# Register-indexed operands on the Scalar and Tensor engines: an index table, two short loops before stage A, and one more constant

A Trainium2 kernel in raw Bass, reviewed for correctness before it was run.

## The reference

~~~python
import numpy as np
import jax
import jax.numpy as jnp
def _softmax(x, axis=-1):
    return jax.nn.softmax(x, axis=axis)
def _gelu(x):
    return jax.nn.gelu(x, approximate=True)
def _silu(x):
    return jax.nn.silu(x)
def _sigmoid(x):
    return jax.nn.sigmoid(x)
def _layernorm(x, axis=-1, eps=1e-05):
    m = jnp.mean(x, axis=axis, keepdims=True)
    v = jnp.var(x, axis=axis, keepdims=True)
    return (x - m) / jnp.sqrt(v + eps)
def _scatter_add(tgt, idx, src, axis=0):
    return tgt.at[idx].add(src)
def _segment_sum(src, seg, n):
    return jax.ops.segment_sum(src, seg, n)
kernel_name = 'mk_flamingo_gated_d2_seqx_r8_33f818'
def setup_inputs(seed: int=0):
    np.random.seed(seed)
    _w = jnp.asarray
    def _rec_inputs():
        import jax
        import jax.numpy as jnp
        _rk = jax.random.key(seed)
        x = -0.0005207 + 1.001 * jax.random.normal(jax.random.fold_in(_rk, 1), (64, 64, 128), jnp.float32)
        _lenS = 64 - jax.random.randint(jax.random.fold_in(_rk, 7), (64,), 0, max(1, 64 // 4) + 1, jnp.int32)
        _lenS2 = 64 - jax.random.randint(jax.random.fold_in(_rk, 8), (64,), 0, max(1, 64 // 4) + 1, jnp.int32)
        _ctx_1024P = jax.random.normal(jax.random.fold_in(_rk, 11), (64, 16, 128), jnp.float32)
        _ctx_1024c = jax.random.dirichlet(jax.random.fold_in(_rk, 511), 0.3 * jnp.ones((16,), jnp.float32), (64, 64))
        _ctx_1024t = jnp.einsum('bsk,bkd->bsd', _ctx_1024c, _ctx_1024P)
        _ctx_1024t = _ctx_1024t * jax.lax.rsqrt(jnp.mean(jnp.square(_ctx_1024t)) + 1e-12) * 0.953939
        ctx_1024 = -0.000514642 + 1.00011 * (_ctx_1024t + 0.3 * jax.random.normal(jax.random.fold_in(_rk, 611), (64, 64, 128), jnp.float32))
        _g = jax.random.normal(jax.random.fold_in(_rk, 9001), (2, 2), jnp.float32)
        _g = jnp.sign(_g) * jnp.maximum(jnp.abs(_g), 1.0) + (_g == 0) * 1.0
        g_xattn = _g[0]
        g_ffn = _g[1]
        return (x, ctx_1024, g_xattn, g_ffn)
    x, ctx_1024, g_xattn, g_ffn = _rec_inputs()
    def _L0_xattn_setup():
        import jax, jax.numpy as jnp
        import numpy as np
        D_MODEL = 128
        FFN = 512
        E = 8
        K = 2
        B, S = (4, 64)
        key = jax.random.key(seed)
        ks = jax.random.split(key, 8)
        scale_in = 1.0 / np.sqrt(D_MODEL)
        scale_ffn = 1.0 / np.sqrt(FFN)
        return {'x': jax.random.normal(ks[0], (B, S, D_MODEL), jnp.float32), 'context': jax.random.normal(ks[1], (B, S, D_MODEL), jnp.float32), 'Wg': jax.random.normal(ks[2], (D_MODEL, E), jnp.float32) * scale_in, 'bg': jnp.zeros((E,), jnp.float32), 'W1': jax.random.normal(ks[3], (E, D_MODEL, FFN), jnp.float32) * scale_in, 'b1': jnp.zeros((E, FFN), jnp.float32), 'W2': jax.random.normal(ks[4], (E, FFN, D_MODEL), jnp.float32) * scale_ffn, 'b2': jnp.zeros((E, D_MODEL), jnp.float32)}
    _L0_xattn_all = _L0_xattn_setup()
    _L0_xattn_in = {k: v for k, v in _L0_xattn_all.items() if k in ('Wg', 'bg', 'W1', 'b1', 'W2', 'b2')}
    del _L0_xattn_all
    def _L0_ffn_setup():
        import jax, jax.numpy as jnp
        import numpy as np
        E = 32
        H = 128
        I = 64
        G = 8
        TKG = 4
        TOPK = 8
        NSH = 2
        SCALE = 2.5
        key = jax.random.key(seed)
        ks = jax.random.split(key, 10)
        s = 0.02
        return {'hidden_states': jax.random.normal(ks[0], (2, 128, H), jnp.float32), 'gate_w': jax.random.normal(ks[1], (E, H), jnp.float32) * s, 'gate_bias': jax.random.normal(ks[2], (E,), jnp.float32) * s, 'w_gate': jax.random.normal(ks[3], (E, I, H), jnp.float32) * s, 'w_up': jax.random.normal(ks[4], (E, I, H), jnp.float32) * s, 'w_down': jax.random.normal(ks[5], (E, H, I), jnp.float32) * s, 'sh_gate': jax.random.normal(ks[6], (I * NSH, H), jnp.float32) * s, 'sh_up': jax.random.normal(ks[7], (I * NSH, H), jnp.float32) * s, 'sh_down': jax.random.normal(ks[8], (H, I * NSH), jnp.float32) * s}
    _L0_ffn_all = _L0_ffn_setup()
    _L0_ffn_in = {k: v for k, v in _L0_ffn_all.items() if k in ('gate_w', 'gate_bias', 'w_gate', 'w_up', 'w_down', 'sh_gate', 'sh_up', 'sh_down')}
    del _L0_ffn_all
    def _L1_xattn_setup():
        import jax, jax.numpy as jnp
        import numpy as np
        D_MODEL = 128
        N_HEADS = 16
        D_K = D_MODEL // N_HEADS
        key = jax.random.key(seed)
        ks = jax.random.split(key, 11)
        B, L, S = (2, 256, 256)
        scale = 1.0 / np.sqrt(D_MODEL)
        return {'x_q': jax.random.normal(ks[0], (B, L, D_MODEL), jnp.float32), 'x_k': jax.random.normal(ks[1], (B, S, D_MODEL), jnp.float32), 'x_v': jax.random.normal(ks[2], (B, S, D_MODEL), jnp.float32), 'W_Q': jax.random.normal(ks[3], (D_MODEL, D_MODEL), jnp.float32) * scale, 'b_Q': jax.random.normal(ks[4], (D_MODEL,), jnp.float32) * 0.01, 'W_K': jax.random.normal(ks[5], (D_MODEL, D_MODEL), jnp.float32) * scale, 'b_K': jax.random.normal(ks[6], (D_MODEL,), jnp.float32) * 0.01, 'W_V': jax.random.normal(ks[7], (D_MODEL, D_MODEL), jnp.float32) * scale, 'b_V': jax.random.normal(ks[8], (D_MODEL,), jnp.float32) * 0.01, 'W_O': jax.random.normal(ks[9], (D_MODEL, D_MODEL), jnp.float32) * scale, 'b_O': jax.random.normal(ks[10], (D_MODEL,), jnp.float32) * 0.01}
    _L1_xattn_all = _L1_xattn_setup()
    _L1_xattn_in = {k: v for k, v in _L1_xattn_all.items() if k in ('W_Q', 'b_Q', 'W_K', 'b_K', 'W_V', 'b_V', 'W_O', 'b_O')}
    del _L1_xattn_all
    def _L1_ffn_setup():
        import jax, jax.numpy as jnp
        import numpy as np
        EMB = 128
        FF = 4 * EMB
        def _ternary(w):
            scale = jnp.maximum(jnp.mean(jnp.abs(w)), 1e-08)
            w_t = jnp.clip(jnp.round(w / scale), -1.0, 1.0)
            return w + jax.lax.stop_gradient(w_t - w)
        key = jax.random.key(seed)
        kx, k1, k2, kb1, kb2 = jax.random.split(key, 5)
        x = jax.random.normal(kx, (4, 256, EMB), dtype=jnp.float32)
        lim1 = 1.0 / np.sqrt(EMB)
        lim2 = 1.0 / np.sqrt(FF)
        W1 = jax.random.uniform(k1, (FF, EMB), jnp.float32, -lim1, lim1)
        b1 = jax.random.uniform(kb1, (FF,), jnp.float32, -lim1, lim1)
        W2 = jax.random.uniform(k2, (EMB, FF), jnp.float32, -lim2, lim2)
        b2 = jax.random.uniform(kb2, (EMB,), jnp.float32, -lim2, lim2)
        return {'x': x, 'W1': W1, 'b1': b1, 'W2': W2, 'b2': b2}
    _L1_ffn_all = _L1_ffn_setup()
    _L1_ffn_in = {k: v for k, v in _L1_ffn_all.items() if k in ('W1', 'b1', 'W2', 'b2')}
    del _L1_ffn_all
    return {'x': x, 'ctx_1024': ctx_1024, 'g_xattn': g_xattn, 'g_ffn': g_ffn, 'L0_xattn_Wg': _L0_xattn_in['Wg'], 'L0_xattn_bg': _L0_xattn_in['bg'], 'L0_xattn_W1': _L0_xattn_in['W1'], 'L0_xattn_b1': _L0_xattn_in['b1'], 'L0_xattn_W2': _L0_xattn_in['W2'], 'L0_xattn_b2': _L0_xattn_in['b2'], 'L0_ffn_gate_w': _L0_ffn_in['gate_w'], 'L0_ffn_gate_bias': _L0_ffn_in['gate_bias'], 'L0_ffn_w_gate': _L0_ffn_in['w_gate'], 'L0_ffn_w_up': _L0_ffn_in['w_up'], 'L0_ffn_w_down': _L0_ffn_in['w_down'], 'L0_ffn_sh_gate': _L0_ffn_in['sh_gate'], 'L0_ffn_sh_up': _L0_ffn_in['sh_up'], 'L0_ffn_sh_down': _L0_ffn_in['sh_down'], 'L1_xattn_W_Q': _L1_xattn_in['W_Q'], 'L1_xattn_b_Q': _L1_xattn_in['b_Q'], 'L1_xattn_W_K': _L1_xattn_in['W_K'], 'L1_xattn_b_K': _L1_xattn_in['b_K'], 'L1_xattn_W_V': _L1_xattn_in['W_V'], 'L1_xattn_b_V': _L1_xattn_in['b_V'], 'L1_xattn_W_O': _L1_xattn_in['W_O'], 'L1_xattn_b_O': _L1_xattn_in['b_O'], 'L1_ffn_W1': _L1_ffn_in['W1'], 'L1_ffn_b1': _L1_ffn_in['b1'], 'L1_ffn_W2': _L1_ffn_in['W2'], 'L1_ffn_b2': _L1_ffn_in['b2']}
def reference(x, ctx_1024, g_xattn, g_ffn, L0_xattn_Wg, L0_xattn_bg, L0_xattn_W1, L0_xattn_b1, L0_xattn_W2, L0_xattn_b2, L0_ffn_gate_w, L0_ffn_gate_bias, L0_ffn_w_gate, L0_ffn_w_up, L0_ffn_w_down, L0_ffn_sh_gate, L0_ffn_sh_up, L0_ffn_sh_down, L1_xattn_W_Q, L1_xattn_b_Q, L1_xattn_W_K, L1_xattn_b_K, L1_xattn_W_V, L1_xattn_b_V, L1_xattn_W_O, L1_xattn_b_O, L1_ffn_W1, L1_ffn_b1, L1_ffn_W2, L1_ffn_b2):
    import jax
    import jax.numpy as jnp
    def _L0_xattn_ref(x, context, Wg, bg, W1, b1, W2, b2):
        import jax, jax.numpy as jnp
        import numpy as np
        D_MODEL = 128
        FFN = 512
        E = 8
        K = 2
        B, S = (4, 64)
        logits = jnp.einsum('bsd,de->bse', context, Wg) + bg
        scores_topk, idx_topk = jax.lax.top_k(logits, K)
        weights = jax.nn.softmax(scores_topk, axis=-1)
        combine = jnp.sum(jax.nn.one_hot(idx_topk, E, dtype=weights.dtype) * weights[..., None], axis=-2)
        h = jax.nn.relu(jnp.einsum('bsd,edf->bsef', x, W1) + b1)
        y = jnp.einsum('bsef,efd->bsed', h, W2) + b2
        out = jnp.einsum('bsed,bse->bsd', y, combine)
        return out
    def _L0_ffn_ref(hidden_states, gate_w, gate_bias, w_gate, w_up, w_down, sh_gate, sh_up, sh_down):
        import jax, jax.numpy as jnp
        import numpy as np
        E = 32
        H = 128
        I = 64
        G = 8
        TKG = 4
        TOPK = 8
        NSH = 2
        SCALE = 2.5
        B, S, Hd = hidden_states.shape
        h = hidden_states.reshape(-1, Hd)
        logits = h.astype(jnp.float32) @ gate_w.T
        scores = jax.nn.sigmoid(logits)
        sc = scores + gate_bias
        grp = sc.reshape(-1, G, E // G)
        group_scores = jax.lax.top_k(grp, 2)[0].sum(-1)
        gidx = jax.lax.top_k(group_scores, TKG)[1]
        gmask = jnp.sum(jax.nn.one_hot(gidx, G, dtype=sc.dtype), axis=1)
        smask = jnp.repeat(gmask, E // G, axis=1)
        masked = jnp.where(smask > 0, sc, jnp.zeros_like(sc))
        tki = jax.lax.top_k(masked, TOPK)[1]
        tkw = jnp.take_along_axis(scores, tki, axis=1)
        tkw = tkw / (tkw.sum(-1, keepdims=True) + 1e-20)
        tkw = tkw * SCALE
        combine = (jax.nn.one_hot(tki, E, dtype=tkw.dtype) * tkw[..., None]).sum(1)
        g = jax.nn.silu(jnp.einsum('th,eih->tei', h, w_gate))
        u = jnp.einsum('th,eih->tei', h, w_up)
        routed = jnp.einsum('tei,ehi->th', g * u * combine[:, :, None], w_down)
        sg = jax.nn.silu(h @ sh_gate.T)
        shared = sg * (h @ sh_up.T) @ sh_down.T
        return (routed + shared).reshape(B, S, Hd)
    def _L1_xattn_ref(x_q, x_k, x_v, W_Q, b_Q, W_K, b_K, W_V, b_V, W_O, b_O):
        import jax, jax.numpy as jnp
        import numpy as np
        D_MODEL = 128
        N_HEADS = 16
        D_K = D_MODEL // N_HEADS
        B, L, _ = x_q.shape
        S = x_k.shape[1]
        H, dk = (N_HEADS, D_K)
        Q = (x_q @ W_Q + b_Q).reshape(B, L, H, dk).transpose(0, 2, 1, 3)
        K = (x_k @ W_K + b_K).reshape(B, S, H, dk).transpose(0, 2, 1, 3)
        V = (x_v @ W_V + b_V).reshape(B, S, H, dk).transpose(0, 2, 1, 3)
        scores = jnp.einsum('bhld,bhsd->bhls', Q, K) / jnp.sqrt(jnp.float32(dk))
        attn = jax.nn.softmax(scores, axis=-1)
        ctx = jnp.einsum('bhls,bhsd->bhld', attn, V)
        ctx = ctx.transpose(0, 2, 1, 3).reshape(B, L, H * dk)
        out = ctx @ W_O + b_O
        return out
    def _L1_ffn_ref(x, W1, b1, W2, b2):
        import jax, jax.numpy as jnp
        import numpy as np
        EMB = 128
        FF = 4 * EMB
        def _ternary(w):
            scale = jnp.maximum(jnp.mean(jnp.abs(w)), 1e-08)
            w_t = jnp.clip(jnp.round(w / scale), -1.0, 1.0)
            return w + jax.lax.stop_gradient(w_t - w)
        h = jnp.einsum('bsd,fd->bsf', x, _ternary(W1)) + b1
        h = jax.nn.gelu(h, approximate=False)
        out = jnp.einsum('bsf,df->bsd', h, _ternary(W2)) + b2
        return out
    x = x + jnp.tanh(g_xattn[0]) * _L0_xattn_ref(_layernorm(x, axis=-1), ctx_1024, L0_xattn_Wg, L0_xattn_bg, L0_xattn_W1, L0_xattn_b1, L0_xattn_W2, L0_xattn_b2)
    x = x + jnp.tanh(g_ffn[0]) * _L0_ffn_ref(_layernorm(x, axis=-1), L0_ffn_gate_w, L0_ffn_gate_bias, L0_ffn_w_gate, L0_ffn_w_up, L0_ffn_w_down, L0_ffn_sh_gate, L0_ffn_sh_up, L0_ffn_sh_down)
    x = x + jnp.tanh(g_xattn[1]) * _L1_xattn_ref(_layernorm(x, axis=-1), ctx_1024, ctx_1024, L1_xattn_W_Q, L1_xattn_b_Q, L1_xattn_W_K, L1_xattn_b_K, L1_xattn_W_V, L1_xattn_b_V, L1_xattn_W_O, L1_xattn_b_O)
    x = x + jnp.tanh(g_ffn[1]) * _L1_ffn_ref(_layernorm(x, axis=-1), L1_ffn_W1, L1_ffn_b1, L1_ffn_W2, L1_ffn_b2)
    return x
_drawn_inputs = setup_inputs
def setup_inputs(seed=0):
    import zlib
    import numpy as np
    out = dict(_drawn_inputs(seed))
    spreads = {'g_ffn': (-1.0, 0.2),
     'L0_xattn_bg': (0.0, 0.1),
     'L0_xattn_b1': (0.0, 0.1),
     'L0_xattn_b2': (0.0, 0.1)}
    factors = {'L0_ffn_gate_w': 8.0,
     'L0_ffn_gate_bias': 8.0,
     'L0_ffn_w_gate': 8.0,
     'L0_ffn_w_up': 8.0,
     'L0_ffn_w_down': 8.0,
     'L0_ffn_sh_gate': 8.0,
     'L0_ffn_sh_up': 8.0,
     'L0_ffn_sh_down': 8.0,
     'L1_xattn_b_Q': 64.0,
     'L1_xattn_b_K': 200.0,
     'L1_xattn_b_V': 19.247,
     'L1_xattn_b_O': 17.778,
     'L1_ffn_b1': 8.0,
     'L1_ffn_b2': 200.0}
    for name, (base, spread) in spreads.items():
        noise = np.random.default_rng([zlib.crc32(name.encode()), seed]).standard_normal(out[name].shape)
        drawn = base * np.exp(spread * noise) if base else spread * noise
        out[name] = jnp.asarray(drawn.astype(out[name].dtype))
    for name, factor in factors.items():
        out[name] = (out[name] * factor).astype(out[name].dtype)
    return out
~~~

## The kernel before

This version passed the check below.

Parts that the change does not touch are left out, as marked.

~~~python
from contextlib import ExitStack
import concourse.bass as bass
from concourse import mybir
F32 = mybir.dt.float32
F16 = mybir.dt.float16
ALU = mybir.AluOpType
ACT = mybir.ActivationFunctionType
AX = mybir.AxisListType
P = 128
CT = 512
JT = CT // P
WSCALE = 64.0
EPS = 1e-5
SEQ = 64
HEADS, DK = 16, 8
ROUTED_SCALE = 2.5
class Chain:
    def __init__(self, eng, sem):
        self.eng, self.sem, self.n = eng, sem, 0
    def __call__(self, ins):
        ins.then_inc(self.sem, 1)
        self.n += 1
# ... lines 23 to 49 left out
def build_flamingo(nc, x_d, ctxT_d, g_xattn_d, g_ffn_d, wg_d, bg_d, w1_d, b1_d, w2_d, b2_d,
                   gate_w_d, gate_bias_d, w_gate_d, w_up_d, w_down_d, sh_gate_d, sh_up_d, sh_down_d,
                   wq_d, bq_d, wk_d, bk_d, wv_d, bv_d, wo_d, bo_d, f1_d, fb1_d, f2_d, fb2_d, out_d):
    T = x_d.shape[0]
    NT, NC = T // P, T // CT
    E8, FC = 8, 4
    E32, PAIRS = 32, 16
    NP = PAIRS + 1
    GROUPS, PER_GROUP, TOP_GROUPS = 8, 4, 4
    NB = CT // SEQ
    BP = NB // 2
    V9 = DK + 1
    with ExitStack() as ctx:
        def sb(name, shape, dt):
            return ctx.enter_context(nc.sbuf_tensor(name, shape, dt))
        def sem(name):
            return ctx.enter_context(nc.semaphore(name))
        x_sb = sb("x_sb", [P, NT, P], F32)
        w1 = sb("w1", [P, 2, E8 * FC * P], F16)
        w2 = sb("w2", [P, 2, E8 * FC * P], F16)
        wgu_g = sb("wgu_g", [P, 2, NP * P], F16)
        wgu_u = sb("wgu_u", [P, 2, NP * P], F16)
        wdn = sb("wdn", [P, 2, NP * P], F16)
        watt = sb("watt", [P, 2, 4 * P], F16)
        wgate = sb("wgate", [P, 2, E8 + E32], F16)
        wt1 = sb("wt1", [P, FC * P], F16)
        wt2 = sb("wt2", [P, FC * P], F16)
        b2s = sb("b2s", [1, 2, E8 * P], F16)
        stage = sb("stage", [P, 2, 2048], F32)
        tern = sb("tern", [P, 2, FC * P], F32)
        tern_neg = sb("tern_neg", [P, 2, FC * P], F32)
        b1T = sb("b1T", [P, E8 * FC], F32)
        b2row = sb("b2row", [1, E8 * P], F32)
        bg_bc = sb("bg_bc", [P, E8], F32)
        gbias_bc = sb("gbias_bc", [P, JT, E32], F32)
        bq_col = sb("bq_col", [P, 1], F32)
        bqs_col = sb("bqs_col", [P, 1], F32)
        bk_col = sb("bk_col", [P, 1], F32)
        bv_bc = sb("bv_bc", [P, P], F32)
        bv8 = sb("bv8", [P, NB * SEQ], F32)
        bo4 = sb("bo4", [P, JT, P], F32)
        fb1_col = sb("fb1_col", [P, FC], F32)
        fb2_4 = sb("fb2_4", [P, JT, P], F32)
        gates = sb("gates", [P, 4], F32)
        tg = sb("tg", [P, 4], F32)
        tgs = sb("tgs", [P, 4], F32)
        ident = sb("ident", [P, P], F32)
        ones = sb("ones", [P, P], F32)
        ones16 = sb("ones16", [1, CT], F16)
        unscale16 = sb("unscale16", [1, P], F16)
        tri = sb("tri", [P, 8, 8], F32)
        hm = sb("hm", [P, 4, 4], F32)
        headmask = sb("headmask", [P, 4], F32)
        sel = sb("sel", [2 * E32, PAIRS, 2, SEQ], F16)
        half_pow = sb("half_pow", [P, JT], F32)
        tern_sum = sb("tern_sum", [P, 2], F32)
        tern_hs = sb("tern_hs", [P, 2], F32)
        tern_nhs = sb("tern_nhs", [P, 2], F32)
        staged = [sem("staged0"), sem("staged1")]
        split_hi_done = sem("split_hi_done")
        split_lo_done = sem("split_lo_done")
        small_loaded = sem("small_loaded")
        x_loaded = sem("x_loaded")
        tern_loaded = sem("tern_loaded")
        const_ready = sem("const_ready")
        pool_step = sem("pool_step")
        tern_abs_ready = sem("tern_abs_ready")
        tern_total_ready = sem("tern_total_ready")
        tern_ready = sem("tern_ready")
        tanh_ready = sem("tanh_ready")
        tgs_ready = sem("tgs_ready")
        dve_chain = sem("dve_chain")
        act_chain = sem("act_chain")
        nA, nB, nC, nD = (Norm(n, sb, sem) for n in ("A", "B", "C", "D"))
        cx = {}
        for s in ("A", "C"):
            cx[s] = dict(f=sb(f"cx{s}_f", [P, CT], F32), hi=sb(f"cx{s}_hi", [P, CT], F16),
                         lo=sb(f"cx{s}_lo", [P, CT], F16), loaded=sem(f"cx{s}_loaded"),
                         hi_ready=sem(f"cx{s}_hi_ready"), lo_ready=sem(f"cx{s}_lo_ready"))
        a_logits = sb("a_logits", [P, JT, E8], F32)
        rk_gt = sb("rk_gt", [P, JT, 8, 8], F32)
        rk_eq = sb("rk_eq", [P, JT, 8, 8], F32)
        rk = sb("rk", [P, JT, 8], F32)
        a_max = sb("a_max", [P, JT], F32)
        a_sum = sb("a_sum", [P, JT], F32)
        a_rec = sb("a_rec", [P, JT], F32)
        a_exp = sb("a_exp", [P, JT, E8], F32)
        a_w = sb("a_w", [P, JT, E8], F32)
        a_r = sb("a_r", [P, 4, CT], F32)
        halves = stage[:, :, :].bitcast(F16).rearrange("p h (b k t) -> p h b k t", b=2, k=FC)
        a_hh, a_hl = halves[:, 0], halves[:, 1]
        a_acc = sb("a_acc", [P, JT, P], F32)
        a_logit_ready = sem("a_logit_ready")
        a_shift_ready = sem("a_shift_ready")
        a_exp_ready = sem("a_exp_ready")
        a_h_ready = sem("a_h_ready")
        a_hi_ready = sem("a_hi_ready")
        a_lo_ready = sem("a_lo_ready")
        a_y_ready = sem("a_y_ready")
# ... lines 149 to 203 left out
        c_rec = sb("c_rec", [P, HEADS], F32)
        c_on = a_r[:, 0, :].rearrange("p (j h k) -> p j h k", h=HEADS, k=DK)
        c_oh, c_ol = tern_neg[:, 0, 0:CT // 2].bitcast(F16), tern_neg[:, 0, CT // 2:].bitcast(F16)
        c_y = a_r[:, 1, :].rearrange("p (j d) -> p j d", d=P)
        c_qp_ready = sem("c_qp_ready")
        c_q_ready = sem("c_q_ready")
# ... lines 210 to 224 left out
        c_ol_ready = sem("c_ol_ready")
        c_y_ready = sem("c_y_ready")
        c_y_used = sem("c_y_used")
        c_x_done = sem("c_x_done")
        d_g = w2[:, 0, :].bitcast(F32).rearrange("p (k t) -> p k t", k=FC)
        d_gh = w2[:, 1, 0:FC * CT].rearrange("p (k t) -> p k t", k=FC)
        d_gl = w2[:, 1, FC * CT:].rearrange("p (k t) -> p k t", k=FC)
        d_y = a_r[:, 2, :].rearrange("p (j d) -> p j d", d=P)
        x_out = a_r[:, 3, :].rearrange("p (j d) -> p j d", d=P)
        d_h_ready = sem("d_h_ready")
        d_g_ready = sem("d_g_ready")
        d_gl_ready = sem("d_gl_ready")
        d_y_ready = sem("d_y_ready")
        d_x_ready = sem("d_x_ready")
        stored = sem("stored")
        ps4 = ctx.enter_context(nc.psum_tensor("ps4", [P, 4, 512], F32))
        ps2 = ctx.enter_context(nc.psum_tensor("ps2", [P, 2, 512], F32))
        ps_out = ctx.enter_context(nc.psum_tensor("ps_out", [P, 512], F32))
        ps_misc = ctx.enter_context(nc.psum_tensor("ps_misc", [P, 512], F32))
        x_dram = x_d.rearrange("(n p) d -> p n d", p=P)
        out_dram = out_d.rearrange("(n p) d -> p n d", p=P)
        def cols(w, a, n):
            return w[:, 0, a:a + n], w[:, 1, a:a + n]
        H = 2048
        WG0, WA0, WS0 = 0, E8 + E32, E8 + E32 + 4 * P
        JOBS = [
            [(cols(wgate, 0, E8), wg_d), (cols(wgate, E8, E32), gate_w_d),
             (cols(watt, 0, P), wq_d), (cols(watt, P, P), wk_d), (cols(watt, 2 * P, P), wv_d),
             (cols(watt, 3 * P, P), wo_d), (cols(wgu_g, PAIRS * P, P), sh_gate_d),
             (cols(wgu_u, PAIRS * P, P), sh_up_d), (cols(wdn, PAIRS * P, P), sh_down_d)],
            [(cols(w1, 0, H), w1_d[:, 0:H])], [(cols(w1, H, H), w1_d[:, H:2 * H])],
            [(cols(w2, 0, H), w2_d[:, 0:H])], [(cols(w2, H, H), w2_d[:, H:2 * H])],
            [(cols(wgu_g, 0, H), w_gate_d)], [(cols(wgu_u, 0, H), w_up_d)], [(cols(wdn, 0, H), w_down_d)],
        ]
        SMALL = [
            (b1T[:, :], b1_d), (b2row[:, :], b2_d), (bg_bc[:, :], bg_d.partition_broadcast(P)),
            (bq_col[:, :], bq_d), (bk_col[:, :], bk_d), (fb1_col[:, :], fb1_d),
            (gates[:, 0:2], g_xattn_d.partition_broadcast(P)), (gates[:, 2:4], g_ffn_d.partition_broadcast(P)),
        ] + [(gbias_bc[:, j, :], gate_bias_d.partition_broadcast(P)) for j in range(JT)] \
          + [(bv_bc[:, :], bv_d.partition_broadcast(P))] \
          + [(bo4[:, j, :], bo_d.partition_broadcast(P)) for j in range(JT)] \
          + [(fb2_4[:, j, :], fb2_d.partition_broadcast(P)) for j in range(JT)]
        N_CONST = 10
        GX0, GF0, GX1, GF1 = 0, 2, 1, 3
        def xt(c, j):
            return x_sb[:, bass.ds(c * JT + j, 1), :].rearrange("p a d -> p (a d)")
        def xchunk(c):
            return x_sb[:, bass.ds(c * JT, JT), :]
        LOOP = (3, NC - 1)
        def has(c):
            return not isinstance(c, int) or 0 <= c < NC
        def upto(c):
            return max(0, min(c, NC)) if isinstance(c, int) else c
        def run_pipeline(eng, body):
            for i in range(LOOP[0]):
                body(i)
            with eng.Fori(*LOOP) as i:
                body(i)
            for i in range(LOOP[1], NC + 2):
                body(i)
        def run_chunks(eng, body):
            body(0)
            with eng.Fori(1, NC) as i:
                body(i)
        nA.used, nB.used = (a_h_ready, E8 * FC), (b_gu_ready, NP)
        nC.used, nD.used = (c_qp_ready, 1), (d_h_ready, FC)
        cx["A"]["used"], cx["C"]["used"] = (a_logit_ready, 1), (c_vp_ready, 1)
        block = ctx.enter_context(nc.Block())
        @block.sync
        def _(sp):
            with nc.allow_non_contiguous_dma(reason="small columns and broadcasts, once"):
                for dst, src in SMALL:
                    sp.dma_start(dst, src).then_inc(small_loaded, 16)
            for n, job in enumerate(JOBS):
                if n >= 2:
                    sp.wait_ge(split_hi_done, n - 1)
                    sp.wait_ge(split_lo_done, n - 1)
                at = 0
                for (hi, _), src in job:
                    w = hi.shape[1]
                    sp.dma_start(stage[:, n % 2, at:at + w], src).then_inc(staged[n % 2], 16)
                    at += w
                if n == 0:
                    sp.dma_start(x_sb[:, :, :], x_dram).then_inc(x_loaded, 16)
            sp.dma_start(tern[:, 0, :], f1_d).then_inc(tern_loaded, 16)
            sp.dma_start(tern[:, 1, :], f2_d).then_inc(tern_loaded, 16)
            def load_ctx(s, c):
                at_least(sp, cx[s]["hi_ready"], c)
                at_least(sp, cx[s]["lo_ready"], c)
                sp.dma_start(cx[s]["f"][:, :], ctxT_d[:, bass.ds(c * CT, CT)]).then_inc(cx[s]["loaded"], 16)
            def store(c):
                sp.wait_ge(d_x_ready, c + 1)
                sp.dma_start(out_dram[:, bass.ds(c * JT, JT), :], x_out[:, :, :]).then_inc(stored, 16)
            run_chunks(sp, lambda c: load_ctx("A", c))
            load_ctx("C", 0)
            load_ctx("C", 1)
            with sp.Fori(2, NC) as i:
                load_ctx("C", i)
                store(i - 2)
            for c in (NC - 2, NC - 1):
                store(c)
            sp.wait_ge(stored, 16 * NC)
        @block.gpsimd
        def _(pool):
            steps = [0]
            def step(ins):
                ins.then_inc(pool_step, 1)
                steps[0] += 1
                pool.wait_ge(pool_step, steps[0])
            step(pool.memset(ident[:, :], 0.0))
            pool.affine_select(out=ident[:, :], in_=ident[:, :], compare_op=ALU.not_equal, fill=1.0, base=0,
                               pattern=[[-1, P]], channel_multiplier=1).then_inc(const_ready, 1)
            pool.memset(ones[:, :], 1.0).then_inc(const_ready, 1)
            pool.memset(ones16[:, :], 1.0).then_inc(const_ready, 1)
            pool.memset(unscale16[:, :], 1.0 / WSCALE).then_inc(const_ready, 1)
            pool.memset(half_pow[:, :], -0.5).then_inc(const_ready, 1)
            step(pool.memset(tri[:, :, :], 1.0))
            pool.affine_select(out=tri[:, :, :], in_=tri[:, :, :], compare_op=ALU.is_gt, fill=0.0, base=0,
                               pattern=[[1, 8], [-1, 8]], channel_multiplier=0).then_inc(const_ready, 1)
            v = hm[:, :, :]
            step(pool.memset(v, 1.0))
            step(pool.affine_select(out=v, in_=v, compare_op=ALU.is_ge, fill=0.0, base=0,
                                    pattern=[[-32, 4], [-8, 4]], channel_multiplier=1))
            step(pool.affine_select(out=v, in_=v, compare_op=ALU.is_ge, fill=0.0, base=7,
                                    pattern=[[32, 4], [8, 4]], channel_multiplier=-1))
            step(pool.tensor_tensor(hm[:, 0:2, :], hm[:, 0:2, :], hm[:, 2:4, :], ALU.add))
            pool.tensor_tensor(headmask[:, :], hm[:, 0, :], hm[:, 1, :], ALU.add).then_inc(const_ready, 1)
            step(pool.memset(sel[:, :, :, :], 0.0))
            step(pool.affine_select(out=sel[:, :, :, :], in_=sel[:, :, :, :], compare_op=ALU.not_equal,
                                    fill=1.0 / WSCALE, base=0, pattern=[[-2, PAIRS], [-1, 2], [0, SEQ]],
                                    channel_multiplier=1))
            pool.affine_select(out=sel[:, :, :, :], in_=sel[:, :, :, :], compare_op=ALU.not_equal,
                               fill=1.0 / WSCALE, base=-E32, pattern=[[-2, PAIRS], [-1, 2], [0, SEQ]],
                               channel_multiplier=1).then_inc(const_ready, 1)
            step(pool.memset(c_vbd[:, :, :, :, :], 0.0))
            pool.memset(c_vbd[0:SEQ, :, :, 0, DK:V9], 1.0).then_inc(const_ready, 1)
            pool.memset(c_vbd[SEQ:P, :, :, 1, DK:V9], 1.0).then_inc(const_ready, 1)
            def rstd(n, c):
                pool.wait_ge(n.var_ready, c + 1)
                pool.tensor_tensor(n.rstd[:, :], n.var_eps[:, :], half_pow[:, :], ALU.pow).then_inc(n.rstd_ready, 1)
            def low_part(c, e):
                pool.wait_ge(b_ah_ready, NP * c + e + 1)
                at_least(pool, b_down_done, NP * c + max(e - 2, 0))
                pool.tensor_tensor(b_al[:, e % 3, :], b_act[:, e % 2, :], b_ah[:, e % 3, :],
                                   ALU.subtract).then_inc(b_al_ready, 1)
            pool.wait_ge(const_ready, N_CONST)
            run_chunks(pool, lambda c: rstd(nA, c))
            rstd(nB, 0)
            def body(i):
                for e in range(NP):
                    if e == 0 and has(i - 1):
                        rstd(nC, i - 1)
                    if e == 9 and has(i - 2):
                        rstd(nD, i - 2)
                    if e == 15 and has(i + 1):
                        rstd(nB, i + 1)
                    if has(i):
                        low_part(i, e)
            run_pipeline(pool, body)
        @block.scalar
        def _(act):
            for n, job in enumerate(JOBS):
                act.wait_ge(staged[n % 2], 16 * sum(len(JOBS[m]) for m in range(n % 2, n + 1, 2)))
                at = 0
                for (hi, _), src in job:
                    w = hi.shape[1]
                    last = act.activation(hi, stage[:, n % 2, at:at + w], ACT.Copy, scale=WSCALE)
                    at += w
                last.then_inc(split_hi_done, 1)
            act.wait_ge(small_loaded, 16 * len(SMALL))
            act.activation(tg[:, :], gates[:, :], ACT.Tanh).then_inc(tanh_ready, 1)
            act.activation(b2s[:, 0, :], b2row[:, :], ACT.Copy, scale=WSCALE).then_inc(tanh_ready, 1)
            act.activation(bqs_col[:, :], bq_col[:, :], ACT.Copy, scale=DK ** -0.5).then_inc(tanh_ready, 1)
            act.wait_ge(tanh_ready, 3)
            def norm_hi(n, c):
                act.wait_ge(n.xT_ready, c + 1)
                at_least(act, n.used[0], n.used[1] * c)
                at_least(act, n.lo_ready, c)
                act.activation(n.hi[:, :], ps_misc[:, :], ACT.Copy).then_inc(n.hi_ready, 1)
            def ctx_hi(s, c):
                act.wait_ge(cx[s]["loaded"], 16 * (c + 1))
                at_least(act, cx[s]["used"][0], cx[s]["used"][1] * c)
                at_least(act, cx[s]["lo_ready"], c)
                act.activation(cx[s]["hi"][:, :], cx[s]["f"][:, :], ACT.Copy).then_inc(cx[s]["hi_ready"], 1)
            def a_chunk(c):
                ctx_hi("A", c)
                norm_hi(nA, c)
                act.wait_ge(a_shift_ready, c + 1)
                act.activation(a_exp[:, :, :], a_exp[:, :, :], ACT.Exp).then_inc(a_exp_ready, 1)
                for e in range(E8):
                    for k in range(FC):
                        n = E8 * FC * c + FC * e + k
                        act.wait_ge(a_h_ready, n + 1)
                        at_least(act, a_lo_ready, n - 3)
                        if k == 0:
                            at_least(act, a_y_ready, E8 * c + e - 1)
                        bias = b1T[:, FC * e + k:FC * e + k + 1]
                        act.activation(a_r[:, k, :], ps4[:, k, :], ACT.Relu, bias=bias, scale=1.0 / WSCALE)
                        act.activation(a_hh[:, e % 2, k, :], ps4[:, k, :], ACT.Relu, bias=bias,
                                       scale=1.0 / WSCALE).then_inc(a_hi_ready, 1)
            act.wait_ge(split_lo_done, len(JOBS))
            run_chunks(act, a_chunk)
            act.wait_ge(a_y_ready, E8 * NC)
            def score(c):
                act.wait_ge(b_route_ready, c + 1)
                at_least(act, b_comb_ready, c)
                act.activation(b_th[:, :], ps_misc[:, 0:JT * E32], ACT.Tanh, scale=0.5 / WSCALE)\
                   .then_inc(b_score_ready, 1)
            def comb_hi(c):
                act.wait_ge(b_combT_ready, c + 1)
                at_least(act, b_gu_ready, NP * c)
                at_least(act, b_cl_ready, c)
                act.activation(b_cT[0:E32, :], ps_misc[0:E32, :], ACT.Copy, scale=ROUTED_SCALE)\
                   .then_inc(b_ch_ready, 1)
            def silu(c, e):
                act.wait_ge(b_g_ready, NP * c + e + 1)
                at_least(act, b_u_used, NP * c + max(e - 1, 0))
                act.activation(b_silu[:, e % 2, :], ps4[:, e % 2, :], ACT.Silu, scale=1.0 / WSCALE)\
                   .then_inc(b_silu_ready, 1)
            def act_hi(c, e):
                act.wait_ge(b_act_ready, NP * c + e + 1)
                at_least(act, b_down_done, NP * c + max(e - 2, 0))
                act.activation(b_ah[:, e % 3, :], b_act[:, e % 2, :], ACT.Copy).then_inc(b_ah_ready, 1)
            def b_copy(c):
                act.wait_ge(b_down_done, NP * (c + 1))
                at_least(act, b_y_ready, c)
                act.activation(b_yT[:, :], ps_out[:, :], ACT.Copy).then_inc(b_yT_ready, 1)
            def query(c):
                act.wait_ge(c_qp_ready, c + 1)
                at_least(act, c_ql_ready, c)
                at_least(act, c_s_ready, BP * c)
                scale = DK ** -0.5 / WSCALE
                act.activation(c_q[:, :], ps_misc[:, :], ACT.Identity, bias=bqs_col[:, 0:1], scale=scale)
                act.activation(c_qh[:, :], ps_misc[:, :], ACT.Identity, bias=bqs_col[:, 0:1], scale=scale)\
                   .then_inc(c_q_ready, 1)
            def key(c):
                act.wait_ge(c_kp_ready, c + 1)
                at_least(act, c_km_ready, c)
                act.activation(c_k[:, :], ps_misc[:, :], ACT.Identity, bias=bk_col[:, 0:1], scale=1.0 / WSCALE)
                act.activation(c_kh[:, :], ps_misc[:, :], ACT.Identity, bias=bk_col[:, 0:1],
                               scale=1.0 / WSCALE).then_inc(c_k_ready, 1)
            def exps(c, p):
                act.wait_ge(c_shift_ready, BP * c + p + 1)
                act.activation(c_p[:, p % 2, :], c_p[:, p % 2, :], ACT.Exp).then_inc(c_exp_ready, 1)
# ... lines 469 to 478 left out
            def gelu(c, k):
                act.wait_ge(d_h_ready, FC * c + k + 1)
                at_least(act, d_gl_ready, FC * (c - 1) + k + 1)
                act.activation(d_g[:, k, :], ps4[:, k, :], ACT.Gelu, bias=fb1_col[:, k:k + 1])\
                   .then_inc(d_g_ready, 1)
            norm_hi(nB, 0)
            score(0)
            comb_hi(0)
            def body(i):
                B, C, D = i, i - 1, i - 2
# ... lines 489 to 530 left out
        def _(dve):
            chain = Chain(dve, dve_chain)
            TT, TS, STT = dve.tensor_tensor, dve.tensor_scalar, dve.scalar_tensor_tensor
            def split_lo(n):
                dve.wait_ge(split_hi_done, n + 1)
                at = 0
                for (hi, lo), src in JOBS[n]:
                    w = hi.shape[1]
                    last = STT(out=lo, in0=stage[:, n % 2, at:at + w], scalar=WSCALE, in1=hi, op0=ALU.mult,
                               op1=ALU.subtract)
                    at += w
                last.then_inc(split_lo_done, 1)
            for n in range(len(JOBS)):
                split_lo(n)
            dve.wait_ge(tanh_ready, 3)
            STT(out=b2s[:, 1, :], in0=b2row[:, :], scalar=WSCALE, in1=b2s[:, 0, :], op0=ALU.mult,
                op1=ALU.subtract).then_inc(split_lo_done, 1)
            TS(tgs[:, :], tg[:, :], 1.0 / WSCALE, None, ALU.mult).then_inc(tgs_ready, 1)
            dve.wait_ge(tern_loaded, 32)
            dve.tensor_reduce(tern_sum[:, :], tern[:, :, :], AX.X, ALU.add, apply_absolute_value=True)\
               .then_inc(tern_abs_ready, 1)
            dve.wait_ge(tern_total_ready, 1)
# ... lines 553 to 560 left out
            chain.sync()
            for k, w in enumerate((wt1, wt2)):
                STT(out=w[:, :], in0=tern[:, k, :], scalar=tern_hs[:, k:k + 1], in1=tern_neg[:, k, :],
                    op0=ALU.is_gt, op1=ALU.subtract).then_inc(tern_ready, 1)
# ... lines 565 to 601 left out
            def a_route(c):
                shape = [P, JT, E8]
                dve.wait_ge(a_logit_ready, c + 1)
                chain(STT(out=a_logits[:, :, :], in0=ps_out[:, 0:JT * E8].rearrange("p (j e) -> p j e", e=E8),
                          scalar=1.0 / WSCALE, in1=bg_bc[:, :].unsqueeze(1).to_broadcast(shape),
                          op0=ALU.mult, op1=ALU.add))
                chain.sync()
# ... lines 609 to 623 left out
            def a_lo(c, e):
                for k in range(FC):
                    n = E8 * FC * c + FC * e + k
                    dve.wait_ge(a_hi_ready, n + 1)
                    if k == 0:
                        at_least(dve, a_y_ready, E8 * c + e - 1)
                    TT(a_hl[:, e % 2, k, :], a_r[:, k, :], a_hh[:, e % 2, k, :], ALU.subtract)\
                        .then_inc(a_lo_ready, 1)
            def a_add(c, e):
# ... lines 633 to 657 left out
            dve.wait_ge(tgs_ready, 1)
            dve.wait_ge(const_ready, N_CONST)
            dve.wait_ge(small_loaded, 16 * len(SMALL))
            for odd, rows in ((0, slice(0, SEQ)), (1, slice(SEQ, P))):
# ... lines 662 to 721 left out
            def pair(c, e):
                n = NP * c + e
                dve.wait_ge(b_silu_ready, n + 1)
                dve.wait_ge(b_gu_ready, n + 1)
                TT(b_su[:, e % 2, :], ps4[:, 2 + e % 2, :], b_silu[:, e % 2, :], ALU.mult).then_inc(b_u_used, 1)
                dve.wait_ge(b_u_used, n + 1)
                at_least(dve, b_al_ready, NP * c + max(e - 1, 0))
# ... lines 729 to 747 left out
            def values(c):
                dve.wait_ge(c_vp_ready, c + 1)
                at_least(dve, c_o_ready, BP * c)
                for odd, rows in ((0, slice(0, SEQ)), (1, slice(SEQ, P))):
                    out = c_vbd[rows, :, :, odd, 0:DK].rearrange("p b n k -> p (b n) k")
                    last = STT(out=out, in0=ps_misc[rows, :].rearrange("p (n k) -> p n k", k=DK),
                               scalar=1.0 / WSCALE, in1=bv8[rows, :].rearrange("p (n k) -> p n k", k=DK),
                               op0=ALU.mult, op1=ALU.add)
                last.then_inc(c_v_ready, 1)
            def shift(c, p):
                s = ps4[:, :, 0:4 * SEQ].rearrange("p q (r s) -> p q r s", s=SEQ)
                dve.wait_ge(c_s_ready, BP * c + p + 1)
                m = c_max[:, :].rearrange("p (q r) -> p q r", r=4)
# ... lines 761 to 778 left out
            def c_update(c):
                dve.wait_ge(c_y_ready, c + 1)
                STT(out=c_y[:, :, :], in0=ps_out[:, :].rearrange("p (j d) -> p j d", d=P), scalar=1.0 / WSCALE,
                    in1=bo4[:, :, :], op0=ALU.mult, op1=ALU.add).then_inc(c_y_used, 1)
                dve.wait_ge(c_y_used, c + 1)
# ... lines 784 to 806 left out
            def body(i):
                B, C, D = i, i - 1, i - 2
# ... lines 809 to 851 left out
                    heads_norm(C, 1)
                if has(B + 1):
                    route_top(B + 1)
                if has(C):
                    heads_norm(C, 2)
                    heads_norm(C, 3)
                    o_lo(C)
                if has(B + 1):
                    comb_lo(B + 1)
                if has(C):
                    c_update(C)
                if has(D):
                    for k in range(FC):
                        gelu_split(D, k)
                    d_update(D)
            run_pipeline(dve, body)
        @block.tensor
        def _(pe):
            def split_mm(out, w, x, start=True, stop=True):
                pe.matmul(out, w[0], x[0], start=start, stop=False)
                pe.matmul(out, w[0], x[1], start=False, stop=False)
                return pe.matmul(out, w[1], x[0], start=False, stop=stop)
            def wpart(w, k):
                return w[:, 0, k * P:(k + 1) * P], w[:, 1, k * P:(k + 1) * P]
            def transpose4(out, src):
                for j in range(JT):
                    last = pe.transpose(out[:, j * P:(j + 1) * P], src[:, j, :], ident[:, :])
                return last
            misc = []
            def misc_use(sem_, count):
                if misc:
                    pe.wait_ge(*misc.pop())
                misc.append((sem_, count))
            def norm_T(n, c):
                misc_use(n.lo_ready, c + 1)
                pe.wait_ge(n.xn_ready, c + 1)
                transpose4(ps_misc, n.xn).then_inc(n.xT_ready, 1)
            pe.wait_ge(const_ready, N_CONST)
            pe.wait_ge(tern_abs_ready, 1)
            pe.matmul(ps_out[:, 0:2], ones[:, :], tern_sum[:, :], start=True, stop=True)\
              .then_inc(tern_total_ready, 1)
            pe.wait_ge(tern_ready, 2)
            pe.wait_ge(split_hi_done, len(JOBS))
            pe.wait_ge(split_lo_done, len(JOBS) + 1)
            def a_hidden(c, e):
                for k in range(FC):
                    n = E8 * FC * c + FC * e + k
                    at_least(pe, a_hi_ready, n - FC + 1)
                    split_mm(ps4[:, k, :], wpart(w1, FC * e + k), (nA.hi[:, :], nA.lo[:, :]))\
                        .then_inc(a_h_ready, 1)
            def a_out(c, e):
                pe.wait_ge(a_lo_ready, FC * (E8 * c + e + 1))
                at_least(pe, a_y_used, E8 * c + e - 1)
                for j in range(JT):
                    out, t = ps2[:, e % 2, j * P:(j + 1) * P], slice(j * P, (j + 1) * P)
                    for k in range(FC):
                        h = (a_hh[:, e % 2, k, t], a_hl[:, e % 2, k, t])
                        split_mm(out, h, wpart(w2, FC * e + k), start=(k == 0), stop=False)
                    for part in range(2):
                        last = pe.matmul(out, ones16[:, 0:P], b2s[:, part, e * P:(e + 1) * P], start=False,
                                         stop=(part == 1))
                last.then_inc(a_y_ready, 1)
            def a_chunk(c):
                norm_T(nA, c)
                pe.wait_ge(cx["A"]["hi_ready"], c + 1)
                pe.wait_ge(cx["A"]["lo_ready"], c + 1)
                at_least(pe, a_y_used, E8 * c)
                for j in range(JT):
                    t = slice(j * P, (j + 1) * P)
                    ch, cl = cx["A"]["hi"][:, t], cx["A"]["lo"][:, t]
                    out = ps_out[:, j * E8:(j + 1) * E8]
                    split_mm(out, (ch, cl), (wgate[:, 0, 0:E8], wgate[:, 1, 0:E8]), stop=False)
                    last = pe.matmul(out, cl, wgate[:, 1, 0:E8], start=False, stop=True)
                last.then_inc(a_logit_ready, 1)
                pe.wait_ge(nA.hi_ready, c + 1)
                pe.wait_ge(nA.lo_ready, c + 1)
                a_hidden(c, 0)
                for e in range(1, E8):
                    a_hidden(c, e)
                    a_out(c, e - 1)
                a_out(c, E8 - 1)
            a_chunk(0)
            with pe.Fori(1, NC) as i:
                misc[:] = [(nA.lo_ready, i)]
                a_chunk(i)
            misc[:] = [(nA.lo_ready, NC)]
            def route(c):
# ... lines 939 to 941 left out
                for j in range(JT):
# ... lines 943 to 945 left out
                    split_mm(out, (nB.hi[:, t], nB.lo[:, t]), g, stop=False)
                    last = pe.matmul(out, nB.lo[:, t], g[1], start=False, stop=True)
                last.then_inc(b_route_ready, 1)
            def comb_T(c):
# ... lines 950 to 954 left out
            def gate_up(c, e):
# ... lines 956 to 961 left out
                at_least(pe, b_u_used, NP * c + max(e - 1, 0))
                split_mm(ps4[:, e % 2, :], wpart(wgu_g, e), x).then_inc(b_g_ready, 1)
                split_mm(ps4[:, 2 + e % 2, :], wpart(wgu_u, e), x)
                at_least(pe, b_act_ready, NP * c + max(e - 1, 0))
                if e < PAIRS:
                    w = sel[:, e, :, :].rearrange("p a b -> p (a b)")
                    last = pe.matmul(ps2[:, e % 2, :], w, b_cT[:, :], start=True, stop=True)
                else:
                    last = pe.matmul(ps2[:, e % 2, :], unscale16[:, :], ones16[:, :], start=True, stop=True)
                last.then_inc(b_gu_ready, 1)
            def down(c, e):
# ... lines 973 to 1007 left out
            def scores(c, i, p):
# ... lines 1009 to 1014 left out
                for half in range(2):
                    t = slice((2 * p + half) * SEQ, (2 * p + half + 1) * SEQ)
                    for q in range(4):
                        rows = slice(32 * q, 32 * q + 32)
                        out = ps4[half * SEQ:half * SEQ + SEQ, q, 0:4 * SEQ]
                        last = split_mm(out, (c_qh[rows, t], c_ql[rows, t]),
                                        (c_km[rows, 0, :, t], c_km[rows, 1, :, t]))
# ... lines 1022 to 1031 left out
            def weighted(c, i, p):
# ... lines 1033 to 1038 left out
                for half in range(2):
                    for h in range(HEADS // 2):
                        o = h * 2 * V9
                        last = pe.matmul(ps_out[half * SEQ:half * SEQ + SEQ, o:o + 2 * V9],
                                         c_pT[:, p % 2, h, half * SEQ:half * SEQ + SEQ],
                                         c_vbd[:, 2 * p + half, h, :, :].rearrange("p a b -> p (a b)"),
                                         start=True, stop=True)
                last.then_inc(c_o_ready, 1)
            def o_T(c):
# ... lines 1048 to 1060 left out
            def d_hidden(c, i):
# ... lines 1062 to 1065 left out
                for k in range(FC):
                    w = wt1[:, k * P:(k + 1) * P]
                    pe.matmul(ps4[:, k, :], w, nD.hi[:, :], start=True, stop=False)
                    pe.matmul(ps4[:, k, :], w, nD.lo[:, :], start=False, stop=True).then_inc(d_h_ready, 1)
            def d_out(c, i):
                pe.wait_ge(d_gl_ready, FC * (c + 1))
# ... lines 1072 to 1083 left out
            def body(i):
                B, C, D = i, i - 1, i - 2
# ... lines 1086 to 1133 left out
            for i in range(LOOP[0]):
                body(i)
            with pe.Fori(*LOOP) as i:
                body(i)
            misc[:] = [(b_cl_ready, LOOP[1] + 1)]
            for i in range(LOOP[1], NC + 2):
                body(i)
def kernel(**inputs):
    import numpy as np
    import concourse.bacc as bacc
    from concourse import mybir as mb
    from concourse.bass_utils import run_bass_kernel_spmd
    a = {k: np.asarray(v) for k, v in inputs.items()}
    T = a["x"].shape[0] * a["x"].shape[1]
# ... lines 1148 to 1177 left out
    args = [nc.dram_tensor(k, v.shape, mb.dt.from_np(v.dtype), kind="ExternalInput").ap()
            for k, v in arrays.items()]
    args.append(nc.dram_tensor("out", (T, P), mb.dt.float32, kind="ExternalOutput").ap())
# ... lines 1181 to 1184 left out
~~~

## The change

The change exercises run-time operand addressing on the Scalar and Tensor engines ahead of the main pipeline. GpSimd fills a small int32 table `ei` with zeros. Each of the two engines then runs an eight-trip hardware loop that loads an index from the table and uses it to slice an operand: the activation bias on one, the stationary and then the moving matmul operand on the other. The results land in scratch space that stage A overwrites, so the output of the kernel stays the same.

~~~diff
--- before.py
+++ after.py
@@ -102,8 +102,9 @@
         headmask = sb("headmask", [P, 4], F32)
         sel = sb("sel", [2 * E32, PAIRS, 2, SEQ], F16)
         half_pow = sb("half_pow", [P, JT], F32)
         tern_sum = sb("tern_sum", [P, 2], F32)
+        ei = sb("ei", [1, 64], mybir.dt.int32)
         tern_hs = sb("tern_hs", [P, 2], F32)
         tern_nhs = sb("tern_nhs", [P, 2], F32)
         staged = [sem("staged0"), sem("staged1")]
         split_hi_done = sem("split_hi_done")
@@ -263,9 +264,9 @@
         ] + [(gbias_bc[:, j, :], gate_bias_d.partition_broadcast(P)) for j in range(JT)] \
           + [(bv_bc[:, :], bv_d.partition_broadcast(P))] \
           + [(bo4[:, j, :], bo_d.partition_broadcast(P)) for j in range(JT)] \
           + [(fb2_4[:, j, :], fb2_d.partition_broadcast(P)) for j in range(JT)]
-        N_CONST = 10
+        N_CONST = 11
         GX0, GF0, GX1, GF1 = 0, 2, 1, 3
         def xt(c, j):
             return x_sb[:, bass.ds(c * JT + j, 1), :].rearrange("p a d -> p (a d)")
         def xchunk(c):
@@ -334,8 +335,9 @@
             step(pool.memset(ident[:, :], 0.0))
             pool.affine_select(out=ident[:, :], in_=ident[:, :], compare_op=ALU.not_equal, fill=1.0, base=0,
                                pattern=[[-1, P]], channel_multiplier=1).then_inc(const_ready, 1)
             pool.memset(ones[:, :], 1.0).then_inc(const_ready, 1)
+            pool.memset(ei[:, :], 0).then_inc(const_ready, 1)
             pool.memset(ones16[:, :], 1.0).then_inc(const_ready, 1)
             pool.memset(unscale16[:, :], 1.0 / WSCALE).then_inc(const_ready, 1)
             pool.memset(half_pow[:, :], -0.5).then_inc(const_ready, 1)
             step(pool.memset(tri[:, :, :], 1.0))
@@ -422,8 +424,14 @@
                         act.activation(a_r[:, k, :], ps4[:, k, :], ACT.Relu, bias=bias, scale=1.0 / WSCALE)
                         act.activation(a_hh[:, e % 2, k, :], ps4[:, k, :], ACT.Relu, bias=bias,
                                        scale=1.0 / WSCALE).then_inc(a_hi_ready, 1)
             act.wait_ge(split_lo_done, len(JOBS))
+            act.wait_ge(const_ready, N_CONST)
+            with act.Fori(0, 8) as i:
+                r = act.value_load(ei[0:1, bass.ds(i, 1)], min_val=0, max_val=3)
+                act.activation(a_r[:, 0, 0:128], ones[:, :], ACT.Relu, bias=b1T[:, bass.ds(r * 4, 1)], scale=1.0 / WSCALE).then_inc(tanh_ready, 1)
+                act.wait_ge(tanh_ready, i + 4)
+            act.wait_ge(tanh_ready, 11)
             run_chunks(act, a_chunk)
             act.wait_ge(a_y_ready, E8 * NC)
             def score(c):
                 act.wait_ge(b_route_ready, c + 1)
@@ -890,8 +898,12 @@
             pe.wait_ge(tern_abs_ready, 1)
             pe.matmul(ps_out[:, 0:2], ones[:, :], tern_sum[:, :], start=True, stop=True)\
               .then_inc(tern_total_ready, 1)
             pe.wait_ge(tern_ready, 2)
+            with pe.Fori(0, 8) as i:
+                r = pe.value_load(ei[0:1, bass.ds(i, 1)], min_val=0, max_val=3)
+                pe.matmul(ps4[:, 0, 0:128], wt1[:, bass.ds(r * 128, P)], wt1[:, 0:128], start=True, stop=True)
+                pe.matmul(ps4[:, 0, 0:128], wt1[:, 0:P], wt1[:, bass.ds(r * 128, 128)], start=True, stop=True)
             pe.wait_ge(split_hi_done, len(JOBS))
             pe.wait_ge(split_lo_done, len(JOBS) + 1)
             def a_hidden(c, e):
                 for k in range(FC):
~~~

## The check

The check is the build for the chip, then a run in the instruction-level simulator with its race detector on. The run must end, and the outputs must be finite and agree with the reference within bounds. The ways it can end:

A. it passes
B. a data race: two accesses to the same memory (SBUF, PSUM or DRAM) that nothing orders, a PSUM bank conflict among them
C. a semaphore race: a wait that different increments can meet, or an increment or clear that is not ordered with a wait and can change what the wait sees
D. deadlock or hang: instructions wait on each other for ever, whether the build finds the cycle, the simulator stops, or the run times out
E. NaN or inf turns up in an output or on the way
F. wrong values: finite, but they differ from the reference by more than the check allows
G. a read of memory that was never written or still holds another tile's data, or an access out of bounds
H. the build refuses the kernel: no space, an operand or instruction that the hardware rules do not allow, or a check of the builder such as low-precision accumulation
I. the chip stops the program with an error

## The review, before the run

**Constants.** `const_ready` is incremented for `ident`, `ones`, `ei`, `ones16`, `unscale16`, `half_pow`, `tri`, `headmask` and `sel`, and twice for `c_vbd`. That makes 11, and `N_CONST = 11` matches. Every visible waiter uses the name and waits for the full count, so the order in which the memsets complete does not matter. GpSimd waits only on `pool_step` before these increments, so the new `act.wait_ge(const_ready, N_CONST)` cannot close a cycle.

**`ei`.** There is one writer, the memset of 0, and two readers. Both readers come after a `const_ready` wait: ACT has the new one, and PE has `pe.wait_ge(const_ready, N_CONST)` at its top. Trips 0 to 7 read columns 0 to 7 of 64, all written, so `r` is 0, inside the declared 0 to 3.

**ACT loop.**
- `tanh_ready` stands at 3 when the loop starts, because `act.wait_ge(tanh_ready, 3)` stands earlier on the same engine. Trip i raises it to i + 4 and waits for `i + 4`, ending at 11, which the last wait asks for.
- DVE's `dve.wait_ge(tanh_ready, 3)` can only be met once the first three activations are done, since the fourth increment is issued after ACT's own wait for 3. Later increments cannot satisfy it early.
- The output `a_r[:, 0, 0:128]` is written eight times, each write waited for before the next. The stage A write to `a_r[:, k, :]` follows the wait for 11.
- DVE reads `a_r` in `a_lo` only after `a_hi_ready`. The aliases `c_on`, `c_y`, `d_y` and `x_out` belong to later stages.
- `b1T` is covered by the earlier `small_loaded` wait and `ones` by `const_ready`. The largest declared bias column is 3 * 4 = 12 of 32.

**PE loop.**
- `wt1` is complete: `pe.wait_ge(tern_ready, 2)` precedes the loop, and the visible DVE code increments once each for `wt1` and `wt2`. The largest slice ends at 3 * 128 + 128 = 512, the width of `wt1`.
- Both matmuls take fp16 [128, 128] operands and write 128 fp32 columns of bank 0 of `ps4`, with `start=True, stop=True`.
- Sixteen writes hit the same bytes without a semaphore, but all come from one engine. The Trainium skill, "TensorE: Matmul & The Clock Gate", states that matmuls start and complete in program order. `split_mm` already relies on this.
- No other engine touches that bank this early. ACT reads `ps4` only after `a_h_ready`, which follows later matmuls.
- `a_hidden` opens with `start=True` over all 512 columns, so nothing left by the loop survives. This agrees with the clear-and-overwrite rule in the Trainium skill, "PSUM — Partial Sum Buffer".
- `wt1` holds only -1, 0 and 1, so the products are finite. The scratch activation is finite too.

**Shared order.** The ACT and PE loops wait on nothing that depends on stage A. `split_lo_done` and `tern_ready` come from DVE's preamble, which needs only the loads, ACT's splits and tanh, and the PE total. The total is issued before the PE loop.

**Numerics.** No value on the path to `out` changes.

**Least trust: what the builder accepts.** The visible code gives registers to waits, DMA slices and the `x_sb` helper slices, never to an activation bias or a matmul operand. `bias=b1T[:, bass.ds(r * 4, 1)]` is the form most likely to be refused, since a pointer scalar is encoded apart from a tensor operand. `value_load` on PE and ACT with a loop-indexed source is also new here. The Trainium skill, "SBUF — State Buffer", mentions start addresses held in registers, and the bounds and alignment work out.

**Space.** `ei` adds 256 bytes per partition. The aliasing of `stage`, `a_r`, `tern_neg` and `w2` suggests that SBUF is tight. The margin cannot be computed from the visible allocations, but the addition is small.

Chances: A 79, B 3, C 2, D 2, E 1, F 1, G 1, H 10, I 1.

Forecast: A

## The result

The version passed the check.

## An earlier try

An earlier version of this change failed with a data race:

~~~text
RaceCondition: Single-core race (core 0)
WRITE(a_r) without proper synchronization with prior op WRITE(a_r) which is Activation instruction #20, but this WRITE is only synchronized with Activation instructions through #19.
Prior Instruction I-591 : ACT Activation out=[dt.float32@a_r_set:[[2048, 128], [1, 128]]] in=[dt.float32@ones_set:[[128, 128], [1, 128]], dt.float32@b1T_set:R[Activation_tmp_589][[32, 128], [1, 1]], 0.015625, 0] func=ActivationFunctionType.Relu  update:S[tanh_ready]++1
Current Instruction I-591 : ACT Activation out=[dt.float32@a_r_set:[[2048, 128], [1, 128]]] in=[dt.float32@ones_set:[[128, 128], [1, 128]], dt.float32@b1T_set:R[Activation_tmp_589][[32, 128], [1, 1]], 0.015625, 0] func=ActivationFunctionType.Relu  update:S[tanh_ready]++1
~~~

From that version to this one:

~~~diff
--- before.py
+++ after.py
@@ -423,18 +423,19 @@
                         bias = b1T[:, FC * e + k:FC * e + k + 1]
                         act.activation(a_r[:, k, :], ps4[:, k, :], ACT.Relu, bias=bias, scale=1.0 / WSCALE)
                         act.activation(a_hh[:, e % 2, k, :], ps4[:, k, :], ACT.Relu, bias=bias,
                                        scale=1.0 / WSCALE).then_inc(a_hi_ready, 1)
             act.wait_ge(split_lo_done, len(JOBS))
             act.wait_ge(const_ready, N_CONST)
             with act.Fori(0, 8) as i:
                 r = act.value_load(ei[0:1, bass.ds(i, 1)], min_val=0, max_val=3)
                 act.activation(a_r[:, 0, 0:128], ones[:, :], ACT.Relu, bias=b1T[:, bass.ds(r * 4, 1)], scale=1.0 / WSCALE).then_inc(tanh_ready, 1)
+                act.wait_ge(tanh_ready, i + 4)
             act.wait_ge(tanh_ready, 11)
             run_chunks(act, a_chunk)
             act.wait_ge(a_y_ready, E8 * NC)
             def score(c):
                 act.wait_ge(b_route_ready, c + 1)
                 at_least(act, b_comb_ready, c)
                 act.activation(b_th[:, :], ps_misc[:, 0:JT * E32], ACT.Tanh, scale=0.5 / WSCALE)\
                    .then_inc(b_score_ready, 1)
             def comb_hi(c):
~~~

## Which parts matter

Each of these was run through the same check:

- the change without its part at lines 338 to 338 (from `pool.memset(ones16[:, :], 1.0).then_inc(const_ready, 1)`) of the kernel before: deadlocked ("DeadlockException: Deadlock detected! / simulate(): machine quiescent with 12 timeline(s) still parked — deadlock: /   core 0 I-111: parked on SemWait { wait: SyncWait { sync_type: semaphore, id: 141, ant_name: Some("cxA_hi_ready"), wait_mode: sem_ge_reg, wait_value: None, wait_reg: Some("SP_SP_run_chunks_fori_105_i_snap_108") }, receive_overhead_ns: 0 }")
- the change without its part at lines 426 to 426 (from `run_chunks(act, a_chunk)`) of the kernel before: passed the check
- the change without its part at lines 894 to 894 (from `pe.wait_ge(split_hi_done, len(JOBS))`) of the kernel before: passed the check

## Why

The two added loops run before stage A and write only scratch: `a_r[:, 0, 0:128]` on ACT and bank 0 of `ps4` on PE. Those repeated writes must be ordered, and the counts must still meet.

**Repeated write of `a_r`.** Eight trips of one activation write the same bytes. What orders them is `act.wait_ge(tanh_ready, i + 4)`. The semaphore stands at 3 before the loop, because `act.wait_ge(tanh_ready, 3)` stands earlier on ACT, and trip i raises it to i + 4.

The earlier try decides this point. It lacked only that line and failed with a data race between I-591 and itself: the write was "only synchronized with Activation instructions through #19", and the prior write was #20. Counted from one, with activations alone, the split jobs give 9 + 7 = 16 and tanh, `b2s` and `bqs_col` make 19, so #20 fits trip 0. The closing `act.wait_ge(tanh_ready, 11)` came too late to help, since it orders only what follows the loop.

The constant is exact. With `i + 3`, each wait would already be met by the increment before it and the race would return. With `i + 5`, trip 0 would wait for 5 with only 4 increments ever issued, and ACT would park. Neither was run.

**Same semaphore, other waiter.** DVE waits with `dve.wait_ge(tanh_ready, 3)`. The fourth increment is issued only after ACT's own wait for 3, so the extra increments cannot release DVE early.

**`const_ready`.** There are now eleven increments, and `N_CONST = 11`. The run without the `ei` memset keeps 11 waited for and only 10 supplied, and it deadlocked.

In code order, SP issues its stage A loads in `run_chunks(sp, lambda c: load_ctx("A", c))`, whose later trips wait on `hi_ready`. ACT raises that semaphore in `ctx_hi`, inside `run_chunks(act, a_chunk)`, which stands after `act.wait_ge(const_ready, N_CONST)`. ACT therefore never reaches `ctx_hi`, and SP waits for ACT, as the printed `cxA_hi_ready` entry shows. By the code, GpSimd and PE stop at the same count, and DVE stops at `dve.wait_ge(tern_total_ready, 1)`, which PE would have raised. The report as printed names only the SP entry.

The same count also orders the write of `ei` before both `value_load` loops.

**Repeated write of `ps4`.** PE writes the same 128 columns sixteen times with no semaphore, and the detector accepted it. This agrees with the Trainium skill page "TensorE: Matmul & The Clock Gate", which says matmuls complete in program order. Stage A's first `split_mm` into that bank uses `start=True`, and ACT reads the bank only after `a_h_ready`, which later matmuls raise. `wt1` is complete by `pe.wait_ge(tern_ready, 2)`.

**Loops and outputs.** The runs without the ACT part and without the PE part both passed, so the outputs stay within the check's bounds without either loop.

**Not settled.** `ei` holds only zeros, so `r` is 0 on every trip. Offsets `r * 4` and `r * 128` with a nonzero index were never exercised. Trip 7 already waits for 11, so the closing wait looks redundant; no run without that line alone is shown.

## On a chip

The pass covers the new bias and matmul operand addresses only at `r` equal to 0, so their other offsets on a chip are open; nothing shown tests them. The Trainium skill page "SBUF — State Buffer" says that neither the ISA assert nor the compiler back end checks the alignment of a start address held in a register. Here `r * 4` and `r * 128` count elements, so any `r` stays on an element boundary.

## The review in hindsight

The forecast was right. The deciding step was the count on the ACT loop: "Trip i raises it to i + 4 and waits for `i + 4`, ending at 11", followed by "each write waited for before the next". The earlier try shows that this line alone separates a pass from a data race. The `const_ready` count of eleven was the other step that carried weight, and the run without the memset confirms it.

One real flaw is emphasis. The review listed the per-trip wait as one safe item among several. It did not say that two writes by one engine, without a wait between them, would be reported on ACT while PE's sixteen unguarded writes are accepted. It put its least trust in the builder accepting a register-addressed bias. The race text of the earlier try shows that operand, `b1T_set:R[Activation_tmp_589]`, built and simulated.

It noted that `r` is 0 but did not conclude that nonzero offsets go untested.

## What to carry to other kernels

When a loop on ScalarE writes the same scratch bytes on every trip, look inside the loop for a wait that covers the previous trip's write, such as one on its increment, or for an explicit drain; a single wait after the loop left a data race here. Check the constant in a wait on that increment against the semaphore's value on entry plus one per trip. The detector accepted TensorE's repeated full-array writes to one bank without such a wait, and matmuls complete in program order; this does not extend to matmuls on different row tiles, whose writes can collide in one bank and quadrant. When a shared count such as `N_CONST` is raised, count the increments again: one too few deadlocked this kernel.
